# A change to a kernel

A Trainium2 kernel in Tile for eight cores. Each change is traced through the code before it is run; then its result is given, and at the end why.

## The inputs

From the reference program:

~~~python
kernel_name = 'mk_adj_resnorm_d2_adj_r2_18570c'
_drawn_inputs = setup_float32
def setup_float32(seed: int=0):
    np.random.seed(seed)
    _w = jnp.asarray
    def _rec_inputs():
        import jax
        import jax.numpy as jnp
        _gk = jax.random.key(0)
        x = -0.0005207 + 1.001 * jax.random.normal(jax.random.fold_in(_gk, 1), (4096, 128), jnp.float32)
        _a = jax.random.bernoulli(jax.random.fold_in(_gk, 2), 0.00390625, (4096, 4096))
        _a = jnp.logical_or(_a, jnp.swapaxes(_a, -1, -2))
        _a = jnp.logical_or(_a, jnp.eye(4096, dtype=bool))
        _af = _a.astype(jnp.float32)
        _af = _af * jax.random.uniform(jax.random.fold_in(_gk, 3), (4096, 4096), jnp.float32, 0.05, 5.41998)
        adj = _af
        return (x, adj)
    x, adj = _rec_inputs()
    def _L0_gnn_setup():
        import jax, jax.numpy as jnp
        import numpy as np
        N = 4096
        C = 128
        key = jax.random.key(0)
        k1, k2, k3 = jax.random.split(key, 3)
        x = jax.random.normal(k1, (N, C), dtype=jnp.float32)
        evals = jax.random.uniform(k2, (N,), dtype=jnp.float32)
        evecs = jax.random.normal(k3, (N, N), dtype=jnp.float32)
        t = jnp.ones((1,), dtype=jnp.float32)
        return {'x': x, 'evals': evals, 'evecs': evecs, 't': t}
    _L0_gnn_all = _L0_gnn_setup()
    _L0_gnn_in = {k: v for k, v in _L0_gnn_all.items() if k in ('evals', 't')}
    del _L0_gnn_all
    def _L1_gnn_setup():
        import jax, jax.numpy as jnp
        import numpy as np
        key = jax.random.key(0)
        k1, k2, k3, k4 = jax.random.split(key, 4)
        N, H = (4096, 128)
        inputs = jax.random.normal(k1, (N, H), dtype=jnp.float32)
        adj = jax.random.uniform(k2, (N, N), dtype=jnp.float32)
        W = jax.random.normal(k3, (H, H), dtype=jnp.float32)
        b = jax.random.normal(k4, (H,), dtype=jnpp.float32) if False else jax.random.normal(k4, (H,), dtype=jnp.float32)
        return {'inputs': inputs, 'adj': adj, 'W': W, 'b': b}
    _L1_gnn_all = _L1_gnn_setup()
    _L1_gnn_in = {k: v for k, v in _L1_gnn_all.items() if k in ('W', 'b')}
    del _L1_gnn_all
    return {'x': x, 'adj': adj, 'L0_gnn_evals': _L0_gnn_in['evals'], 'L0_gnn_t': _L0_gnn_in['t'], 'L1_gnn_W': _L1_gnn_in['W'], 'L1_gnn_b': _L1_gnn_in['b']}
def setup_float32(seed=0):
    import zlib
    import numpy as np
    out = dict(_drawn_inputs(seed))
    spreads = {}
    factors = {}
    for name, (base, spread) in spreads.items():
        noise = np.random.default_rng([zlib.crc32(name.encode()), seed]).standard_normal(out[name].shape)
        drawn = base * np.exp(spread * noise) if base else spread * noise
        out[name] = jnp.asarray(drawn.astype(out[name].dtype))
    for name, factor in factors.items():
        out[name] = (out[name] * factor).astype(out[name].dtype)
    return out
def setup_inputs():
    return {k: jnp.asarray(v).astype(jnp.bfloat16) for k, v in setup_float32(0).items()}
~~~

## The kernel

This version passes the check below.

~~~python
import concourse.bass as bass
from concourse import mybir
G = [list(range(8))]
BF = mybir.dt.bfloat16
F32 = mybir.dt.float32
ALU = mybir.AluOpType
ACTF = mybir.ActivationFunctionType
ENG = mybir.EngineType
def input_shard_spec():
    return {
        "adj": (None, ("core_a", "core_b", "hbm")),
        "L0_gnn_evals": (("core_a", "core_b", "hbm"),),
    }
def kernel(tc, ins, outs):
    nc = tc.nc
    with (
        tc.sbuf_pool(name="sb", bufs=1) as sb,
        tc.psum_pool(name="pmm", bufs=6) as pmm,
        tc.psum_pool(name="prd", bufs=2) as prd,
    ):
        r1 = [sb.tile([128, 9, 129], BF, name=f"r1_{i}") for i in range(4)]
        r2 = [sb.tile([128, 8, 128], BF, name=f"r2_{i}") for i in range(4)]
        og = [sb.tile([128, 8, 2, 128], BF, name=f"og_{i}") for i in range(2)]
        outs_all = [t[:, 0:8, :] for t in r1] + [t[:] for t in r2 + og]
        with tc.collective(replica_groups=G, shared_outs=outs_all, sems=12) as cc:
            with tc.manual_schedule(engines={ENG.PE, ENG.SP, ENG.Pool, ENG.DVE, ENG.Activation}):
                body(nc, tc, cc, sb, pmm, prd, r1, r2, og, ins, outs[0])
def body(nc, tc, cc, sb, pmm, prd, r1, r2, og, ins, out):
    x, adj, ev, t_in = ins["x"], ins["adj"], ins["L0_gnn_evals"], ins["L0_gnn_t"]
    W, b = ins["L1_gnn_W"], ins["L1_gnn_b"]
    ones = sb.tile([128, 128], BF, name="ones")
    ident = sb.tile([128, 128], BF, name="ident")
    nc.vector.memset(ones[:], 1.0)
    x_sb = [sb.tile([128, 512], BF, name=f"x{j}") for j in range(8)]
    A = [sb.tile([128, 4, 512], BF, name=f"A{j}") for j in range(8)]
    def load_x(j, eng):
        eng.dma_start(
            out=x_sb[j][:], in_=x[j * 512 : (j + 1) * 512, :].rearrange("(p i) c -> p (i c)", p=128)
        )
    def load_a(j, i0, i1, eng):
        eng.dma_start(
            out=A[j][:, i0:i1, :],
            in_=adj[j * 512 : (j + 1) * 512, :].rearrange("(p i) k -> p i k", p=128)[:, i0:i1, :],
        )
    load_a(0, 0, 1, nc.sync)
    load_x(0, nc.scalar)
    load_a(0, 1, 2, nc.sync)
    load_a(0, 2, 4, nc.sync)
    load_x(1, nc.scalar)
    load_a(1, 0, 4, nc.sync)
    ev_sb = sb.tile([128, 4], BF, name="ev_sb")
    t_sb = sb.tile([128, 1], BF, name="t_sb")
    for j in range(2, 8):
        load_x(j, nc.sync)
        if j < 7:
            load_a(j, 0, 4, nc.sync)
        else:
            load_a(j, 0, 2, nc.sync)
            load_a(j, 2, 3, nc.sync)
            load_a(j, 3, 4, nc.sync)
    nc.gpsimd.affine_select(
        out=ident[:], in_=ones[:], compare_op=ALU.is_equal, fill=0.0, base=0,
        pattern=[[-1, 128]], channel_multiplier=1,
    )
    nc.gpsimd.dma_start(out=ev_sb[:], in_=ev[:].rearrange("(p k) -> p k", p=128))
    nc.gpsimd.dma_start(out=t_sb[:], in_=t_in[:].unsqueeze(0).to_broadcast([128, 1]))
    W_sb = sb.tile([128, 128], BF, name="W_sb")
    b_sb = sb.tile([128, 128], BF, name="b_sb")
    xo = sb.tile([128, 4, 128], BF, name="xo")
    pid = nc.sync.partition_id()
    nc.sync.dma_start(
        out=xo[:].rearrange("p i c -> p (i c)"),
        in_=x[bass.ds(pid * 512, 512), :].rearrange("(p i) c -> p (i c)", p=128),
    )
    nc.sync.dma_start(out=W_sb[:], in_=W[:, :])
    nc.sync.dma_start(out=b_sb[:], in_=b[:].unsqueeze(0).to_broadcast([128, 128]))
    nt = sb.tile([128, 1], F32, name="nt")
    coef = sb.tile([128, 4], F32, name="coef")
    mhalf = sb.tile([128, 1], F32, name="mhalf")
    nc.vector.memset(mhalf[:], -0.5)
    for i in range(4):
        nc.vector.memset(r1[i][:, 8, 128:129], 1.0)
    AT = [sb.tile([128, 4, 4, 128], BF, name=f"AT{j}") for j in range(8)]
    y = [sb.tile([128, 129], BF, name=f"y{k}") for k in range(4)]
    for k in range(4):
        nc.vector.memset(y[k][:, 128:129], 1.0)
    warm = pmm.tile([128, 128], F32, name="mm")
    for _ in range(18):
        nc.tensor.matmul(warm[:], lhsT=ones[:], rhs=ones[:], start=True, stop=True)
    xs = [prd.tile([128, 2, 128], F32, name="rd") for _ in range(2)]
    def p1(j, i):
        Av = A[j][:].rearrange("p i (q four) -> p i four q", four=4)
        for kt in range(4):
            nc.tensor.matmul(
                xs[kt // 2][:, kt % 2, :], lhsT=Av[:, i, kt, :], rhs=x_sb[j][:, i * 128 : (i + 1) * 128],
                start=(j == 0 and i == 0 and kt % 2 == 0), stop=(j == 7 and i == 3), skip_group_check=True,
            )
    tps = {}
    def tpose(j, i):
        Av = A[j][:].rearrange("p i (q four) -> p i four q", four=4)
        if i % 2 == 0:
            tps[0] = pmm.tile([128, 4, 2, 128], BF, name="mm")
        for kt in range(4):
            nc.tensor.transpose(tps[0][:, kt, i % 2, :], Av[:, i, kt, :], ident[:])
        if i % 2 == 1:
            dst = AT[j][:, :, i - 1 : i + 1, :]
            if i == 1:
                nc.vector.tensor_copy(dst, tps[0][:])
            else:
                nc.scalar.copy(dst, tps[0][:])
    for j in range(7):
        for i in range(4):
            p1(j, i)
            tpose(j, i)
        if j == 3:
            nc.vector.tensor_scalar(out=nt[:], in0=t_sb[:], scalar1=1e-8, scalar2=-1.0, op0=ALU.max, op1=ALU.mult)
            nc.scalar.activation(coef[:], ev_sb[:], ACTF.Exp, scale=nt[:, 0:1])
    for i in range(2):
        p1(7, i)
        tpose(7, i)
    p1(7, 2)
    p1(7, 3)
    for k in range(2):
        nc.vector.tensor_scalar(
            out=y[k][:, 0:128], in0=xs[0][:, k, :], scalar1=coef[:, k : k + 1], scalar2=None, op0=ALU.mult
        )
        nc.scalar.activation(y[k + 2][:, 0:128], xs[1][:, k, :], ACTF.Copy, scale=coef[:, k + 2 : k + 3])
    tpose(7, 2)
    tpose(7, 3)
    for i in range(4):
        nc.gpsimd.tensor_copy(r1[i][:, 8, 0:128], xo[:, i, :])
    s1 = [sb.tile([128, 8, 129], BF, name=f"s1_{i}") for i in range(4)]
    def p2(i, js):
        for j0, j1 in js:
            mp = pmm.tile([128, 3, 129], F32, name="mm")
            for j in range(j0, j1):
                for kt in range(4):
                    nc.tensor.matmul(
                        mp[:, j - j0, :], lhsT=AT[j][:, kt, i, :], rhs=y[kt][:], start=(kt == 0), stop=(kt == 3)
                    )
            if j0 == 3:
                nc.vector.tensor_copy(s1[i][:, j0:j1, :], mp[:, 0 : j1 - j0, :])
            else:
                nc.scalar.copy(s1[i][:, j0:j1, :], mp[:, 0 : j1 - j0, :])
    sems = list(cc.sems)
    def send(k, dst, src, **kw):
        inc = cc.remote_dma_broadcast_einops(dst, src, remote_sem=sems[k], **kw)
        cc.wait_inc(sems[k], inc, acquire=[dst])
    def send1(i):
        send(i, r1[i][:, 0:8, :], s1[i][:], rearrange="R p S f -> S p R f")
    x1 = [sb.tile([128, 128], BF, name=f"x1_{i}") for i in range(4)]
    x1T = [sb.tile([128, 128], BF, name=f"x1T_{i}") for i in range(4)]
    rdeg = [sb.tile([128, 1], F32, name=f"rdeg{i}") for i in range(4)]
    ddeg = [sb.tile([128, 128], BF, name=f"ddeg{i}") for i in range(4)]
    def red1_pe(i):
        v = prd.tile([128, 129], F32, name="rd")
        for r in range(9):
            nc.tensor.matmul(v[:], lhsT=ident[:], rhs=r1[i][:, r, :], start=(r == 0), stop=(r == 8))
        return v
    def red1_dve(i):
        v = sb.tile([128, 129], F32, name=f"v{i}")
        nc.vector.tensor_reduce(
            out=v[:], in_=r1[i][:].rearrange("p r c -> p c r"), axis=mybir.AxisListType.X, op=ALU.add
        )
        return v
    def ln1(i, v):
        st = sb.tile([128, 6], F32, name=f"sta{i}")
        nc.vector.bn_stats(out=st[:], in_=v[:, 0:128])
        mv = sb.tile([128, 2], F32, name=f"mva{i}")
        nc.vector.bn_aggr(out=mv[:], in_=st[:])
        rs = sb.tile([128, 1], F32, name=f"rsa{i}")
        nc.vector.tensor_scalar(out=rs[:], in0=mv[:, 1:2], scalar1=1e-5, scalar2=None, op0=ALU.add)
        nc.gpsimd.tensor_tensor(out=rs[:], in0=rs[:], in1=mhalf[:], op=ALU.pow)
        nc.vector.reciprocal(out=rdeg[i][:], in_=v[:, 128:129])
        nc.vector.tensor_scalar(
            out=x1[i][:], in0=v[:, 0:128], scalar1=mv[:, 0:1], scalar2=rs[:, 0:1], op0=ALU.subtract, op1=ALU.mult
        )
        nc.vector.tensor_scalar(out=ddeg[i][:], in0=ident[:], scalar1=v[:, 128:129], scalar2=None, op0=ALU.mult)
    H = [(0, 3), (3, 6), (6, 8)]
    p2(0, H)
    send1(0)
    p2(1, H)
    send1(1)
    p2(2, H)
    ln1(0, red1_dve(0))
    send1(2)
    p2(3, H)
    ln1(1, red1_dve(1))
    send1(3)
    acc = {}
    s2 = [sb.tile([128, 8, 128], BF, name=f"s2_{i}") for i in range(4)]
    def p3(i, kts, halves=(0, 1)):
        if i not in acc:
            acc[i] = [pmm.tile([128, 4, 128], F32, name="mm") for _ in range(2)]
        for h in halves:
            for kt in kts:
                for q in range(4):
                    nc.tensor.matmul(
                        acc[i][h][:, q, :], lhsT=x1[kt][:], rhs=AT[h * 4 + q][:, kt, i, :],
                        start=(kt == 0 and q == 0), stop=(kt == 3), skip_group_check=True,
                    )
    def fin3(i):
        nc.vector.tensor_copy(s2[i][:, 0:4, :], acc[i][0][:])
        nc.scalar.copy(s2[i][:, 4:8, :], acc[i][1][:])
        send(4 + i, r2[i][:], s2[i][:], rearrange="R p S f -> S p R f")
    def tr(i):
        tp = prd.tile([128, 128], BF, name="rd")
        nc.tensor.transpose(tp[:], x1[i][:], ident[:])
        nc.scalar.copy(x1T[i][:], tp[:])
    for i in range(3):
        p3(i, [0])
    ln1(2, red1_dve(2))
    v3 = red1_pe(3)
    for i in range(3):
        p3(i, [1])
    ln1(3, v3)
    for i in range(3):
        p3(i, [2])
    tr(0)
    tr(1)
    tr(2)
    for i in range(3):
        p3(i, [3])
        fin3(i)
    tr(3)
    o = [sb.tile([128, 128], BF, name=f"o{i}") for i in range(4)]
    hs = [sb.tile([128, 128], F32, name=f"h{i}") for i in range(4)]
    mvb = [sb.tile([128, 2], F32, name=f"mvb{i}") for i in range(4)]
    rsb = [sb.tile([128, 1], F32, name=f"rsb{i}") for i in range(4)]
    def zmm(i):
        z = prd.tile([128, 128], F32, name="rd")
        nc.tensor.matmul(z[:], lhsT=x1T[i][:], rhs=W_sb[:], start=True, stop=False)
        nc.tensor.matmul(z[:], lhsT=ddeg[i][:], rhs=b_sb[:], start=False, stop=False)
        for r in range(8):
            nc.tensor.matmul(z[:], lhsT=r2[i][:, r, :], rhs=W_sb[:], start=False, stop=(r == 7))
        nc.scalar.activation(hs[i][:], z[:], ACTF.Tanh, scale=rdeg[i][:, 0:1])
    def stats(i):
        nc.vector.tensor_tensor(out=hs[i][:], in0=hs[i][:], in1=x1[i][:], op=ALU.add)
        st = sb.tile([128, 6], F32, name=f"stb{i}")
        nc.vector.bn_stats(out=st[:], in_=hs[i][:])
        nc.vector.bn_aggr(out=mvb[i][:], in_=st[:])
        nc.vector.tensor_scalar(out=rsb[i][:], in0=mvb[i][:, 1:2], scalar1=1e-5, scalar2=None, op0=ALU.add)
        nc.gpsimd.tensor_tensor(out=rsb[i][:], in0=rsb[i][:], in1=mhalf[:], op=ALU.pow)
    def apply(i):
        nc.vector.tensor_scalar(
            out=o[i][:], in0=hs[i][:], scalar1=mvb[i][:, 0:1], scalar2=rsb[i][:, 0:1], op0=ALU.subtract, op1=ALU.mult
        )
        send(8 + i, og[i // 2][:, :, i % 2, :], o[i][:], repeat="R p f -> S p R f")
        if i % 2 == 1:
            nc.sync.dma_start(
                out=out[:, :].rearrange("(r p h i) c -> h p r i c", r=8, p=128, h=2)[i // 2], in_=og[i // 2][:]
            )
    p3(3, [0, 1, 2, 3], halves=(0,))
    zmm(0)
    stats(0)
    p3(3, [0, 1, 2, 3], halves=(1,))
    apply(0)
    fin3(3)
    zmm(1)
    stats(1)
    zmm(2)
    apply(1)
    stats(2)
    apply(2)
    zmm(3)
    stats(3)
    apply(3)
~~~

## The check

Each version is built for the chip and then run in the instruction-level simulator with its race detector on. The run must end, and the outputs must be finite and agree with the reference within bounds. A version can fail by a data race, a semaphore race, a deadlock, NaN or inf, wrong values, a read of memory that it has not written, or a refusal by the build. The simulator fills memory that was never written with NaN and refuses most reads of bytes that still belong to an earlier tile. Tile gives a tile its slot at its first write; tiles of one tag take their slots in the order in which the code first writes them, while other ready work may be reordered; a deadlock over slots is found when the kernel is built.

## Change 1, to the kernel above

~~~diff
--- before.py
+++ after.py
@@ -138,10 +138,7 @@
                     nc.tensor.matmul(
                         mp[:, j - j0, :], lhsT=AT[j][:, kt, i, :], rhs=y[kt][:], start=(kt == 0), stop=(kt == 3)
                     )
-            if j0 == 3:
-                nc.vector.tensor_copy(s1[i][:, j0:j1, :], mp[:, 0 : j1 - j0, :])
-            else:
-                nc.scalar.copy(s1[i][:, j0:j1, :], mp[:, 0 : j1 - j0, :])
+            nc.scalar.copy(s1[i][:, j0:j1, :], mp[:, 0 : j1 - j0, :])
     sems = list(cc.sems)
     def send(k, dst, src, **kw):
         inc = cc.remote_dma_broadcast_einops(dst, src, remote_sem=sems[k], **kw)
@@ -163,66 +160,99 @@
             out=v[:], in_=r1[i][:].rearrange("p r c -> p c r"), axis=mybir.AxisListType.X, op=ALU.add
         )
         return v
-    def ln1(i, v):
-        st = sb.tile([128, 6], F32, name=f"sta{i}")
-        nc.vector.bn_stats(out=st[:], in_=v[:, 0:128])
-        mv = sb.tile([128, 2], F32, name=f"mva{i}")
+    mva = [sb.tile([128, 2], F32, name=f"mva{i}") for i in range(4)]
+    rsa = [sb.tile([128, 1], F32, name=f"rsa{i}") for i in range(4)]
+    dg = [sb.tile([128, 1], F32, name=f"dg{i}") for i in range(4)]
+    def lnstats(h, mv, rs, tag):
+        st = sb.tile([128, 6], F32, name=f"st{tag}")
+        nc.vector.bn_stats(out=st[:], in_=h)
         nc.vector.bn_aggr(out=mv[:], in_=st[:])
-        rs = sb.tile([128, 1], F32, name=f"rsa{i}")
-        nc.vector.tensor_scalar(out=rs[:], in0=mv[:, 1:2], scalar1=1e-5, scalar2=None, op0=ALU.add)
-        nc.gpsimd.tensor_tensor(out=rs[:], in0=rs[:], in1=mhalf[:], op=ALU.pow)
+        nc.gpsimd.scalar_tensor_tensor(
+            out=rs[:], in0=mv[:, 1:2], scalar=1e-5, in1=mhalf[:], op0=ALU.add, op1=ALU.pow
+        )
+    def ln1_stats(i, v):
+        lnstats(v[:, 0:128], mva[i], rsa[i], f"a{i}")
         nc.vector.reciprocal(out=rdeg[i][:], in_=v[:, 128:129])
+    def ln1_apply(i, v):
         nc.vector.tensor_scalar(
-            out=x1[i][:], in0=v[:, 0:128], scalar1=mv[:, 0:1], scalar2=rs[:, 0:1], op0=ALU.subtract, op1=ALU.mult
-        )
-        nc.vector.tensor_scalar(out=ddeg[i][:], in0=ident[:], scalar1=v[:, 128:129], scalar2=None, op0=ALU.mult)
+            out=x1[i][:], in0=v[:, 0:128], scalar1=mva[i][:, 0:1], scalar2=rsa[i][:, 0:1],
+            op0=ALU.subtract, op1=ALU.mult,
+        )
+        if i == 3:
+            nc.vector.tensor_copy(dg[i][:], v[:, 128:129])
+            nc.scalar.activation(ddeg[i][:], ident[:], ACTF.Copy, scale=dg[i][:, 0:1])
+        else:
+            nc.scalar.activation(ddeg[i][:], ident[:], ACTF.Copy, scale=v[:, 128:129])
     H = [(0, 3), (3, 6), (6, 8)]
     p2(0, H)
     send1(0)
     p2(1, H)
     send1(1)
     p2(2, H)
-    ln1(0, red1_dve(0))
+    v0 = red1_dve(0)
+    ln1_stats(0, v0)
     send1(2)
+    v1 = red1_dve(1)
     p2(3, H)
-    ln1(1, red1_dve(1))
+    ln1_apply(0, v0)
+    ln1_stats(1, v1)
     send1(3)
+    v2 = red1_dve(2)
+    ln1_apply(1, v1)
     acc = {}
     s2 = [sb.tile([128, 8, 128], BF, name=f"s2_{i}") for i in range(4)]
-    def p3(i, kts, halves=(0, 1)):
+    def p3(i, kt):
         if i not in acc:
             acc[i] = [pmm.tile([128, 4, 128], F32, name="mm") for _ in range(2)]
-        for h in halves:
-            for kt in kts:
-                for q in range(4):
-                    nc.tensor.matmul(
-                        acc[i][h][:, q, :], lhsT=x1[kt][:], rhs=AT[h * 4 + q][:, kt, i, :],
-                        start=(kt == 0 and q == 0), stop=(kt == 3), skip_group_check=True,
-                    )
+        for j in range(8):
+            nc.tensor.matmul(
+                acc[i][j // 4][:, j % 4, :], lhsT=x1[kt][:], rhs=AT[j][:, kt, i, :],
+                start=(kt == 0 and j % 4 == 0), stop=(kt == 3), skip_group_check=True,
+            )
+    def send2(i):
+        send(4 + i, r2[i][:], s2[i][:], rearrange="R p S f -> S p R f")
     def fin3(i):
         nc.vector.tensor_copy(s2[i][:, 0:4, :], acc[i][0][:])
         nc.scalar.copy(s2[i][:, 4:8, :], acc[i][1][:])
-        send(4 + i, r2[i][:], s2[i][:], rearrange="R p S f -> S p R f")
+        send2(i)
     def tr(i):
         tp = prd.tile([128, 128], BF, name="rd")
         nc.tensor.transpose(tp[:], x1[i][:], ident[:])
         nc.scalar.copy(x1T[i][:], tp[:])
+    def p3_last(i):
+        for g in range(4):
+            a = pmm.tile([128, 2, 128], F32, name="mm")
+            for kt in range(4):
+                for q in range(2):
+                    nc.tensor.matmul(
+                        a[:, q, :], lhsT=x1[kt][:], rhs=AT[2 * g + q][:, kt, i, :],
+                        start=(kt == 0 and q == 0), stop=(kt == 3), skip_group_check=True,
+                    )
+            if g % 2 == 0:
+                nc.vector.tensor_copy(s2[i][:, 2 * g : 2 * g + 2, :], a[:])
+            else:
+                nc.scalar.copy(s2[i][:, 2 * g : 2 * g + 2, :], a[:])
+        send2(i)
     for i in range(3):
-        p3(i, [0])
-    ln1(2, red1_dve(2))
+        p3(i, 0)
+    tr(0)
+    ln1_stats(2, v2)
+    for i in range(2):
+        p3(i, 1)
     v3 = red1_pe(3)
+    p3(2, 1)
+    tr(1)
+    ln1_apply(2, v2)
+    ln1_stats(3, v3)
     for i in range(3):
-        p3(i, [1])
-    ln1(3, v3)
-    for i in range(3):
-        p3(i, [2])
-    tr(0)
-    tr(1)
+        p3(i, 2)
+    ln1_apply(3, v3)
     tr(2)
     for i in range(3):
-        p3(i, [3])
+        p3(i, 3)
         fin3(i)
     tr(3)
+    p3_last(3)
     o = [sb.tile([128, 128], BF, name=f"o{i}") for i in range(4)]
     hs = [sb.tile([128, 128], F32, name=f"h{i}") for i in range(4)]
     mvb = [sb.tile([128, 2], F32, name=f"mvb{i}") for i in range(4)]
@@ -236,11 +266,7 @@
         nc.scalar.activation(hs[i][:], z[:], ACTF.Tanh, scale=rdeg[i][:, 0:1])
     def stats(i):
         nc.vector.tensor_tensor(out=hs[i][:], in0=hs[i][:], in1=x1[i][:], op=ALU.add)
-        st = sb.tile([128, 6], F32, name=f"stb{i}")
-        nc.vector.bn_stats(out=st[:], in_=hs[i][:])
-        nc.vector.bn_aggr(out=mvb[i][:], in_=st[:])
-        nc.vector.tensor_scalar(out=rsb[i][:], in0=mvb[i][:, 1:2], scalar1=1e-5, scalar2=None, op0=ALU.add)
-        nc.gpsimd.tensor_tensor(out=rsb[i][:], in0=rsb[i][:], in1=mhalf[:], op=ALU.pow)
+        lnstats(hs[i][:], mvb[i], rsb[i], f"b{i}")
     def apply(i):
         nc.vector.tensor_scalar(
             out=o[i][:], in0=hs[i][:], scalar1=mvb[i][:, 0:1], scalar2=rsb[i][:, 0:1], op0=ALU.subtract, op1=ALU.mult
@@ -250,18 +276,15 @@
             nc.sync.dma_start(
                 out=out[:, :].rearrange("(r p h i) c -> h p r i c", r=8, p=128, h=2)[i // 2], in_=og[i // 2][:]
             )
-    p3(3, [0, 1, 2, 3], halves=(0,))
     zmm(0)
+    zmm(1)
     stats(0)
-    p3(3, [0, 1, 2, 3], halves=(1,))
+    zmm(2)
+    stats(1)
     apply(0)
-    fin3(3)
-    zmm(1)
-    stats(1)
-    zmm(2)
+    zmm(3)
+    stats(2)
     apply(1)
-    stats(2)
+    stats(3)
     apply(2)
-    zmm(3)
-    stats(3)
     apply(3)
~~~

### Trace

1. The diff, hunk by hunk.
 - p2: the DVE branch for `j0 == 3` goes; ACT now evacuates every `mp` (tag "mm") into `s1[i]`.
 - ln1 is split into `lnstats`, `ln1_stats`, `ln1_apply`. New SBUF lists are `mva`, `rsa`, `dg`. The variance add and pow become one `nc.gpsimd.scalar_tensor_tensor`. `ddeg` moves from DVE to ACT.
 - The p2/send1 sequence names v0, v1, v2 and moves their reductions and applies.
 - p3 takes one kt and loops j over 0..7; `send2` is split out; `p3_last` uses four "mm" tiles for i=3.
 - tr(0), tr(1), red1_pe(3) and the ln1 pieces are reordered; tag "rd" changes its sequence.
 - stats uses `lnstats`. In the tail, the zmm, stats and apply calls are reordered.

2. p2. For i=0 the trips are (0,3), (3,6), (6,8), so ACT writes `s1[0][:, 0:3]`, `3:6` and `6:8`, with `mp[:, 0:2]` on the last. All eight rows are written before `send1(0)` reads `s1[0][:]`. The tile [128,3,129] F32 is 1548 bytes, inside one 2 KiB bank. Does the single evacuating engine stall the six "mm" slots for good? The ACT copy waits only on PE's matmuls for that tile, and ACT work ahead of it belongs to earlier tiles. It closes.

3. Pool op. `out=rs[:], in0=mv[:, 1:2], scalar=1e-5, in1=mhalf[:], op0=ALU.add, op1=ALU.pow` gives (var + 1e-5)^(-0.5) if in0 op0 scalar comes first, the same value as the two old instructions. All operands are [128,1] F32 in SBUF; the Trainium skill says that GpSimd cannot touch PSUM, and none of these is in PSUM. For i=3 the PSUM tile v3 goes to `bn_stats` on DVE, not to Pool. Pow on Pool already runs in the old `tensor_tensor`. Whether Pool accepts this fused form is something the Trainium skill does not say; this remains a small build risk. `mhalf` is memset near the start under the same name. `mv` is written by `bn_aggr` immediately before.

4. Names. `lnstats` allocates `st` as sta0..sta3 and stb0..stb3, one allocation each. `mva[i]` and `rsa[i]` are written in `ln1_stats(i)` and read in `ln1_apply(i)`, which always comes later: stats0 before apply0, stats1 before apply1, stats2 before apply2, stats3 before apply3. `dg[0..2]` are neither written nor read; since a slot is taken at first write, they hold none. `dg[3]` is written by DVE before ACT reads it. Growth in SBUF is 128 bytes per partition, the four `dg` tiles padded to 32 bytes each.

5. ddeg on ACT: `ACTF.Copy, scale=v[:, 128:129]` with `ident` as input yields ident times deg, as the old multiply did. The scale pointer is F32 in SBUF for v0..v2, and `dg[3]` for the PSUM one; the Trainium skill allows per-partition [128,1] scale operands. `y[k + 2]` uses the same form with `coef`. The value is right.

6. Queue order around the receives. Pool-side order: send1(0), send1(1), pow0, send1(2), pow1, send1(3). pow0 needs r1[0] from every core, and all cores issue send1(0) first. pow1 needs stats1 on DVE, whose queue reads v0, stats0, v1, apply0, stats1, v2, apply1. Could v1 ahead of apply0 close a cycle? v1 needs send1(1) from all, issued before any pow. apply0 needs pow0, which does not need v1. v2 sits behind stats1 and needs send1(2) from all, issued after pow0 only. apply1 behind v2 holds x1[1], needed by p3(i,1) on PE, and no send1 waits on that PE work: p2(3) precedes it. No cycle. Each reduction still follows its `send`, where `cc.wait_inc(sems[k], inc, acquire=[dst])` stands, so v1 and v2 read arrived data. Semaphores 0..11 are each used once.

7. "rd" slots, two of them. First writes: xs0, xs1, tr0, v3, tr1, tr2, tr3, zmm0..3. tr0 takes a slot freed by the y writes. v3 takes the other. tr1 needs tr0's ACT copy to finish: ACT has ddeg0, ddeg1, then x1T0, all fed by v0 and v1 already. Can tr2 need v3's slot while v3 is live? In code, `ln1_apply(3, v3)` precedes `tr(2)`. Its DVE reads need pow3, which needs v3's matmuls, earlier on PE. ACT's ddeg2 and ddeg3 stand before x1T2 and depend on v2 and `dg[3]` only. PE's p3(i,2) ahead of tr2 needs x1[2] from apply2, which does not need tr2. Closed either way the slots rotate. Every transpose has its source first: x1[0], x1[1] and x1[2] are applied before tr0, tr1 and tr2; x1[3] before tr3.

8. "mm" slots and accumulation. p3(0..2, 0) takes six acc tiles, freed at fin3(0..2); the preceding `mp` tiles are released by ACT copies that lie before ddeg0. p3(i,0) with j=0 and j=4 starts a bank each; j=1 finds clear bits and overwrites; j=7 lands in acc[i][1][:, 3]. kt 1..3 add. Per the Trainium skill, `first_mm` clears a whole 2 KiB bank across the written quadrants; each acc tile owns its bank, so interleaving i is harmless.

9. `p3_last(3)`: g=0 starts at kt=0, q=0; q=1 overwrites cleared columns; last is g=3, q=1, AT[7], kt=3. The rows `2g:2g+2` cover 0..7 of s2[3] before `send2(3)`. Its tiles wait for acc0 and acc1 copies, whose matmuls are earlier on PE. DVE and ACT evacuate different tiles, hence different banks, and Tile orders same-tile accesses.

10. Tail. Pool-side: send4..7, powb0, powb1, send8, powb2, send9, powb3, send10, send11. Every zmm(i) needs r2[i] from sends 4..7, all issued before. zmm2 reuses a slot after tanh0 on ACT; zmm3 after tanh1. stats(i) reads hs[i] after its tanh; apply(i) after its pow. The out DMA for og[0] still follows apply(1), og[1] apply(3). Nothing reads early.

11. Weighing: no ordering, slot or value fault was found. The riskiest access is v3's PSUM slot beside tr2, closed by `ln1_apply(3, v3)` standing before `tr(2)`. The residual doubt is the build's acceptance of the fused Pool op. The forecast is a pass.

Verdict before the run: it passes the check (chance of passing: 77 in 100).

### Result

The version was refused by the build.

~~~text
ValueError: I-668: Engine Pool is invalid for TensorScalarPtr instruction. Must be DVE. A scalar_tensor_tensor runs only on the Vector engine (DVE), and the compiler refuses the program. Use nc.vector.scalar_tensor_tensor
~~~

## Trying a fix

The build refuses an opcode on an engine: message I-668 says that a scalar_tensor_tensor, a TensorScalarPtr instruction, runs only on DVE. The only such call is `nc.gpsimd.scalar_tensor_tensor` in `lnstats`, which change 1 put in place of two instructions; step 3 of the trace left exactly this as a build risk. `ln1_stats` and `stats` both reach it, so one edit covers all eight normalisations. The repair must supply (var + 1e-5)^(-0.5) in `rs` through accepted forms. The fused call on DVE would be another place, but no printed line runs `ALU.pow` there. The DVE add and the Pool `tensor_tensor` pow both built and passed in the kernel before the change, so only this line of the change is undone.

~~~diff
--- before.py
+++ after.py
@@ -168,7 +168,6 @@
         nc.vector.bn_stats(out=st[:], in_=h)
         nc.vector.bn_aggr(out=mv[:], in_=st[:])
-        nc.gpsimd.scalar_tensor_tensor(
-            out=rs[:], in0=mv[:, 1:2], scalar=1e-5, in1=mhalf[:], op0=ALU.add, op1=ALU.pow
-        )
+        nc.vector.tensor_scalar(out=rs[:], in0=mv[:, 1:2], scalar1=1e-5, scalar2=None, op0=ALU.add)
+        nc.gpsimd.tensor_tensor(out=rs[:], in0=rs[:], in1=mhalf[:], op=ALU.pow)
     def ln1_stats(i, v):
         lnstats(v[:, 0:128], mva[i], rsa[i], f"a{i}")
~~~

Both replacement forms passed the build before the change, and the value in `rs` is unchanged. Each normalisation gains one DVE instruction directly behind `bn_aggr`, which waits for nothing new, so no wait cycle is added; no tile or byte is added either. The remaining risk is a second fault hidden by the early refusal, in the new ACT `ddeg` writes or in the reordered "rd" and "mm" slots. The queues recounted from the code close, so a pass is likely. Chance of passing: 90 in 100.

The patched version passed the check.

The run confirms the cause and that nothing hidden behind the refusal fails the check; the patched version was not run on a chip. The patch cures the fault for the check, because the refused form is gone. It gives up the fusion into one instruction, and the add returns to the DVE queue; the rest of change 1 stays. Issuing the fused call from `nc.vector`, as the message suggests, was not tried.

## Why change 1 failed

The rule that decides the case is the message's own: the build accepts this instruction form on one engine only, whatever its operands are. Size, dtype and memory play no part, and neither does the fact that the same ALU operation is accepted on Pool in a `tensor_tensor`. Before the change these lines were protected because the add and the pow were two instructions, each in a form that its engine accepts.

On a chip. The build refuses this version, so no program exists and nothing reaches a chip.

The trace in hindsight. Step 3 stood at the right line and let it through. It checked shape, dtype, memory and arithmetic, then noted that "Pow on Pool already runs in the old `tensor_tensor`". That shows the ALU operation is accepted in a two-input instruction; it says nothing about the engine allowed for a different opcode. The step left this as "a small build risk", and step 11 forecast a pass.

The printed code held a warning: the kernel before the change issues `scalar_tensor_tensor` on no engine, and on Pool it computes only with `affine_select`, `tensor_copy` and `tensor_tensor`. That made the form untested there, though it did not prove a ban; the rule itself comes from the message. The patched version uses only forms that the kernel had already built.

To carry over. When a change fuses two instructions into one, check that the new instruction form itself is allowed on the engine it is issued to; the same ALU operation already running there in another form does not show it.
